# A change to a kernel

A Trainium2 kernel in raw Bass for eight cores. Each change is traced through the code before it is run; then its result is given, and at the end why.

## The inputs

From the reference program:

~~~python
kernel_name = 'mk_seq_preln_d1_jaxref_1024_be196f'
def setup_inputs(seed: int = 0):
    np.random.seed(seed)
    _w = jnp.asarray
    def _L0_attn_setup():
        import jax, jax.numpy as jnp
        import numpy as np
        B, T, E = (2, 2048, 1024)
        H, DH = (16, 64)
        DKV = 256
        DR = 32
        def _rope(x):
            d = x.shape[-1]
            t = x.shape[-2]
            half = d // 2
            inv = 1.0 / 10000.0 ** (jnp.arange(half, dtype=jnp.float32) / half)
            ang = jnp.arange(t, dtype=jnp.float32)[:, None] * inv[None, :]
            cos, sin = (jnp.cos(ang), jnp.sin(ang))
            x1, x2 = (x[..., :half], x[..., half:])
            return jnp.concatenate([x1 * cos - x2 * sin, x2 * cos + x1 * sin], axis=-1)
        key = jax.random.key(seed)
        ks = jax.random.split(key, 9)
        s = 0.02
        return {'x': jax.random.normal(ks[0], (B, T, E), dtype=jnp.float32), 'Wq': jax.random.normal(ks[1], (E, H * DH), dtype=jnp.float32) * s, 'Wqr': jax.random.normal(ks[2], (E, H * DR), dtype=jnp.float32) * s, 'Wkr': jax.random.normal(ks[3], (E, DR), dtype=jnp.float32) * s, 'Wkvd': jax.random.normal(ks[4], (E, DKV), dtype=jnp.float32) * s, 'Wku': jax.random.normal(ks[5], (DKV, H * DH), dtype=jnp.float32) * s, 'Wvu': jax.random.normal(ks[6], (DKV, H * DH), dtype=jnp.float32) * s, 'Wo': jax.random.normal(ks[7], (E, E), dtype=jnp.float32) * s, 'lobo_log': jnp.zeros((H,), dtype=jnp.float32)}
    _L0_attn_in = _L0_attn_setup()
    def _L0_ffn_setup():
        import jax, jax.numpy as jnp
        import numpy as np
        HIDDEN = 1024
        INNER = 4096
        def _weight_quant(w):
            scale = 1.0 / jnp.clip(jnp.mean(jnp.abs(w)), 1e-05)
            wq = jnp.clip(jnp.round(w * scale), -1.0, 1.0) / scale
            return w + jax.lax.stop_gradient(wq - w)
        def _act_quant(x):
            scale = 127.0 / jnp.clip(jnp.max(jnp.abs(x), axis=-1, keepdims=True), 1e-05)
            xq = jnp.clip(jnp.round(x * scale), -128.0, 127.0) / scale
            return x + jax.lax.stop_gradient(xq - x)
        def _bitlinear(x, w):
            return jnp.einsum('bsi,oi->bso', _act_quant(x), _weight_quant(w))
        key = jax.random.key(seed)
        k0, k1, k2, k3 = jax.random.split(key, 4)
        x = jax.random.normal(k0, (4, 2048, HIDDEN), dtype=jnp.float32)
        w_gate = jax.random.normal(k1, (INNER, HIDDEN), dtype=jnp.float32) / np.sqrt(HIDDEN)
        w_up = jax.random.normal(k2, (INNER, HIDDEN), dtype=jnp.float32) / np.sqrt(HIDDEN)
        w_down = jax.random.normal(k3, (HIDDEN, INNER), dtype=jnp.float32) / np.sqrt(INNER)
        return {'x': x, 'w_gate': w_gate, 'w_up': w_up, 'w_down': w_down}
    _L0_ffn_in = _L0_ffn_setup()
    _d = {
        "L0_attn_x": _L0_attn_in["x"],
        "L0_attn_Wq": _L0_attn_in["Wq"],
        "L0_attn_Wqr": _L0_attn_in["Wqr"],
        "L0_attn_Wkr": _L0_attn_in["Wkr"],
        "L0_attn_Wkvd": _L0_attn_in["Wkvd"],
        "L0_attn_Wku": _L0_attn_in["Wku"],
        "L0_attn_Wvu": _L0_attn_in["Wvu"],
        "L0_attn_Wo": _L0_attn_in["Wo"],
        "L0_attn_lobo_log": _L0_attn_in["lobo_log"],
        "L0_ffn_w_gate": _L0_ffn_in["w_gate"],
        "L0_ffn_w_up": _L0_ffn_in["w_up"],
        "L0_ffn_w_down": _L0_ffn_in["w_down"],
    }
    _x0 = _d["L0_attn_x"]
    _d["L0_attn_x"] = jax.random.normal(jax.random.fold_in(jax.random.key(seed), 1), (16, 2048, 1024), dtype=_x0.dtype)
    del _x0
    return _d
~~~

## The kernel

This version passes the check below. Parts that the changes do not touch are left out, as marked.

~~~python
import math
from contextlib import ExitStack
import numpy as np
import ml_dtypes
import concourse.bass as bass
import concourse.mybir as mybir
from concourse.bass_utils import run_bass_kernel_spmd
# ... lines 8 to 13 stand in the diff
NCORE = 8
SEQ = 2
T = 2048
E = 1024
H, DH, DR, DKV = 16, 64, 32, 256
INNER = 4096
NST = 16
# ... lines 21 to 26 stand in the diff
    c["c_ident"] = np.eye(128, dtype=ml_dtypes.bfloat16)
    r = np.arange(128)
    c["c_maskA"] = np.where(r[None, :] <= r[:, None], 0.0, NEG).astype(np.float32)
    c["c_maskT"] = np.where(r[:, None] <= r[None, :], 1.0, 0.0).astype(
# ... lines 31 to 41 stand in the diff
    cos, sin = np.cos(ang), np.sin(ang)
    blk32_cos = np.concatenate([cos, cos], axis=1)
    blk32_sin = np.concatenate([sin, sin], axis=1)
    c["c_cosq"] = np.tile(blk32_cos * SCALE, (1, H)).astype(np.float32)
# ... lines 46 to 49 left out
def build_program():
# ... lines 51 to 65 left out
    din("wgT", [E, INNER], F32)
    din("wuT", [E, INNER], F32)
    din("wdT", [INNER, E], F32)
# ... lines 69 to 78 stand in the diff
        din(name, arr_shape, dt)
    out_d = nc.dram_tensor("out", [SEQ, T, E], F32, kind="ExternalOutput").ap()
    attn_scr = nc.dram_tensor("attn_scr", [SEQ, NST, 128, E], F32,
                              kind="Internal").ap()
    x2_scr = nc.dram_tensor("x2_scr", [SEQ, NST, 128, E], F32,
# ... lines 84 to 91 stand in the diff
        return scope.enter_context(nc.psum_tensor(name, shape, dtype))
    def sem(name):
        return ctx.enter_context(nc.semaphore(name))
    def need(eng, s, n):
        if n > 0:
            eng.wait_ge(s, n)
    c_ident = sb("sb_c_ident", [128, 128], BF16)
    c_maskA = sb("sb_c_maskA", [128, 128], F32)
# ... lines 100 to 108 stand in the diff
    st = sb("st", [128, 16], F32)
    st2 = sb("st2", [128, 16], F32)
    Cbc = sb("Cbc", [128, 256], F32)
    C256 = sb("C256", [1, 256], BF16)
    a127 = sb("a127", [128, NTILE], F32)
# ... lines 114 to 124 stand in the diff
            self.n = 0
        def count(self, inst):
            self.n += 1
            return inst.then_inc(self.s, 1)
        def settle(self, eng):
            if self.n:
                eng.wait_ge(self.s, self.n)
    vown = Own("vector_done")
    const_in = sem("const_in")
# ... lines 134 to 137 left out
    with nc.Block() as blk:
        @blk.sync
        def _(sync):
# ... lines 141 to 161 stand in the diff
                    lb_row[0:1, h:h + 1]).then_inc(c256_done, 1)
            vector.wait_ge(cbc_ps, 1)
            vector.tensor_copy(out=Cbc[:], in_=psS[:, 0:256]).then_inc(
                cbc_done, 1)
        @blk.tensor
        def _(tensor):
            tensor.wait_ge(c256_done, H)
            tensor.matmul(out=psS[:, 0:256], lhsT=c_onesrow[0:1, 0:128],
                          rhs=C256[0:1, 0:256], start=True,
                          stop=True).then_inc(cbc_ps, 1)
# ... lines 172 to 178 left out
    def ln_scalar_square(scalar, L, src, g):
        scalar.activation(out=scr[:], in_=src, func=AF.Square,
                          accum_out=st[:, 1:2]).then_inc(L.sq, 1)
# ... lines 182 to 185 left out
    def ln_vector(vector, L, src, dst, g):
        vown.settle(vector)
        vown.count(vector.reduce_sum(out=st[:, 0:1], in_=src, axis=AX.X))
# ... lines 189 to 196 left out
        vector.scalar_tensor_tensor(
            out=st[:, 5:6], in0=st[:, 3:4], scalar=EPS, in1=st[:, 4:5],
            op0=ALU.add, op1=ALU.subtract).then_inc(L.var, 1)
# ... lines 200 to 210 left out
    def transpose8(tensor, src, rows=128, n=8, width=128, p0=0):
        last = None
        for f in range(n):
            last = tensor.transpose(
                out=psT[p0:p0 + width, 128 * f:128 * f + 128],
                in_=src[:, width * f:width * f + width], identity=c_ident[:])
        return last
# ... lines 218 to 224 left out
        done = 0
# ... lines 226 to 229 left out
    def w_load(sync, W, src_d, kdim, ndim, stg, cols):
        for off, c, k0, kk in w_pieces(kdim, ndim, cols):
            need(sync, W.piece_done, W.n)
            sync.dma_start(
                out=stg[:, 0:c].rearrange("p (k n) -> p k n", k=kk),
                in_=src_d.rearrange("(k p) n -> p k n", p=128)[
                    :, k0:k0 + kk, :]).then_inc(W.piece_in, 16)
            W.n += 1
    def w_convert(vector, W, dst, kdim, ndim, stg, cols):
        for off, c, k0, kk in w_pieces(kdim, ndim, cols):
            W.m += 1
            vector.wait_ge(W.piece_in, 16 * W.m)
            vector.tensor_copy(out=dst[:, off:off + c],
                               in_=stg[:, 0:c]).then_inc(W.piece_done, 1)
# ... lines 244 to 274 left out
        sc = ExitStack()
# ... lines 276 to 279 left out
        stg = sb("stg_%d" % s, [128, 2048], F32, sc)
# ... lines 281 to 303 left out
            def _(scalar):
                for i in range(NST):
                    g = NST * s + i
                    scalar.wait_ge(La.x_in, 16 * (g + 1))
                    need(scalar, a_kr, g)
                    ln_scalar_square(scalar, La, x_st[:], g)
                    ln_scalar_root(scalar, La, g)
# ... lines 311 to 446 left out
        sc = ExitStack()
        wqsb = sb("wq_%d" % s, [128, 8 * E], BF16, sc)
        stg = sb("stgq_%d" % s, [128, 2048], F32, sc)
        with nc.Block() as blk:
            @blk.sync
            def _(sync):
                w_load(sync, Wb, d["wq"], 8, E, stg, 2048)
                for i in range(NST):
                    g = NST * s + i
                    need(sync, Lb.h, g)
                    sync.dma_start(out=x_st[:],
                                   in_=d["x"][s, 128 * i:128 * i + 128, :]
                                   ).then_inc(Lb.x_in, 16)
            @blk.scalar
            def _(scalar):
                for i in range(NST):
                    g = NST * s + i
                    scalar.wait_ge(Lb.x_in, 16 * (g + 1))
                    ln_scalar_square(scalar, Lb, x_st[:], g)
                    ln_scalar_root(scalar, Lb, g)
# ... lines 467 to 521 left out
    def stage_qr(s):
        sc = ExitStack()
        wqrsb = sb("wqr_%d" % s, [128, 8 * 512], BF16, sc)
        stg = sb("stgr_%d" % s, [128, 2048], F32, sc)
        cq = sb("cq_%d" % s, [128, 512], F32, sc)
        sq = sb("sq_%d" % s, [128, 512], F32, sc)
        with nc.Block() as blk:
# ... lines 529 to 545 left out
            def _(scalar):
                for i in range(NST):
                    g = NST * s + i
                    scalar.wait_ge(Lc.x_in, 16 * (g + 1))
                    need(scalar, c_r, g)
                    ln_scalar_square(scalar, Lc, x_st[:], g)
                    ln_scalar_root(scalar, Lc, g)
            @blk.vector
            def _(vector):
# ... lines 555 to 561 left out
                for i in range(NST):
# ... lines 563 to 568 left out
                    vector.tensor_copy(out=hfm[:], in_=psT[:]).then_inc(
# ... lines 570 to 586 left out
                    vector.tensor_tensor(
                        qb3[:, :, 1, :], t13[:, :, 1, :], m23,
                        ALU.add).then_inc(c_r, 1)
# ... lines 590 to 598 left out
            def _(tensor):
                tensor.wait_ge(Wc.piece_done, Wc.m)
                for i in range(NST):
# ... lines 602 to 607 left out
                    for k in range(8):
                        mm = tensor.matmul(
# ... lines 610 to 613 left out
                    mm.then_inc(c_r_ps, 1)
# ... lines 615 to 618 left out
                                   width=32, p0=64).then_inc(c_rT_ps, 1)
# ... lines 620 to 629 stand in the diff
                    for i in range(NST):
# ... lines 631 to 633 left out
                        for c in range((ki + 511) // 512):
                            w = min(512, ki - 512 * c)
                            mm = tensor.matmul(
# ... lines 637 to 642 left out
                        mm.then_inc(s_ps, 1)
            @blk.vector
            def _(vector):
                for h in range(H):
                    for i in range(NST):
# ... lines 648 to 654 left out
                        if i == 0:
                            vown.settle(vector)
                            vector.reduce_max(
                                out=m_all[:, col:col + 1], in_=scr[:, 0:128],
                                axis=AX.X).then_inc(s_max, 1)
                            continue
                        vown.count(vector.reduce_max(
                            out=st2[:, 0:1], in_=psA[:, 0:128 * i],
                            axis=AX.X))
# ... lines 664 to 667 left out
                        vector.tensor_tensor(
                            m_all[:, col:col + 1], st2[:, 0:1], st2[:, 1:2],
                            ALU.max).then_inc(s_max, 1)
                vector.wait_ge(em_done, s + 1)
                vector.tensor_tensor(CEm_all[:], Em_all[:], Cbc[:],
# ... lines 673 to 678 stand in the diff
        sc.close()
# ... lines 680 to 688 left out
    def stage_pv(s):
        sc = ExitStack()
        psB = pst("psB_%d" % s, [128, 1024], F32, sc)
        psPV = pst("psPV_%d" % s, [128, 1024], F32, sc)
        with nc.Block() as blk:
            @blk.tensor
            def _(tensor):
                nd = 256 * s
                for u, h, HF, j in units(s):
# ... lines 698 to 719 left out
                    mm.then_inc(b_ps, 1)
# ... lines 721 to 737 left out
                    mm.then_inc(p_used, 1)
# ... lines 739 to 758 left out
            def _(gpsimd):
                for u, h, HF, j in units(s):
                    if 128 * j < 1024 * HF:
                        continue
                    a = 128 * j - 1024 * HF
                    gpsimd.wait_ge(p_exp, u + 1)
                    need(gpsimd, p_used, u)
                    gpsimd.tensor_tensor(mdiag[:], probsT[:, a:a + 128],
                                         c_maskT[:],
                                         ALU.mult).then_inc(p_diag, 1)
# ... lines 769 to 811 left out
    d_aT_ps, d_aT = sem("d_aT_ps"), sem("d_aT")
# ... lines 813 to 819 stand in the diff
    apb = sb("apb", [128, E], BF16, sc)
# ... lines 821 to 830 left out
    with nc.Block() as blk:
        @blk.sync
        def _(sync):
            sync.dma_start(out=a_cb128[:],
                           in_=d["c_b128t"][:, 0:E]).then_inc(d_c, 16)
            sync.dma_start(out=a_czt[:], in_=d["c_zt"]).then_inc(d_c, 16)
# ... lines 837 to 842 stand in the diff
                need(sync, d_x2, t)
                sync.dma_start(out=x_st[:],
                               in_=d["x"][s, 128 * i:128 * i + 128, :]
                               ).then_inc(Ld.x_in, 16)
        @blk.scalar
        def _(scalar):
            for t in range(NTILE):
                s, i = divmod(t, NST)
                scalar.wait_ge(d_x2, t + 1)
                scalar.dma_start(out=x2_scr[s, i], in_=x2_sb[:]).then_inc(
# ... lines 853 to 856 left out
                scalar.dma_start(
                    out=xq_scr[t].rearrange("c p n -> p c n"),
                    in_=xqfm[:].rearrange("p (c n) -> p c n", c=8)).then_inc(
                        d_xq_out, 16)
            scalar.wait_ge(d_x2_out, 16 * NTILE)
# ... lines 862 to 867 stand in the diff
                vector.wait_ge(d_ap_in, 16 * (t + 1))
# ... lines 869 to 871 left out
                vector.tensor_copy(out=afm[:], in_=psT[:]).then_inc(d_aT, 1)
# ... lines 873 to 875 left out
                vector.tensor_tensor(x2_sb[:], psP[:], x_st[:],
                                     ALU.add).then_inc(d_x2, 1)
# ... lines 878 to 880 left out
                vown.count(vector.tensor_reduce(
                    out=st[:, 10:11], in_=h2_sb[:], axis=AX.X, op=ALU.max,
                    apply_absolute_value=True))
# ... lines 884 to 901 left out
                vown.count(vector.tensor_tensor(lt_sb[:], u_sb[:], i_sb[:],
                                                ALU.is_lt))
                vown.settle(vector)
                need(vector, d_xqT_ps, t)
# ... lines 906 to 916 stand in the diff
                need(tensor, d_xqT, t)
# ... lines 918 to 920 left out
                for k in range(8):
                    for n in range(2):
                        mm = tensor.matmul(
# ... lines 924 to 927 left out
                mm.then_inc(d_o_ps, 1)
# ... lines 929 to 1237 stand in the diff
    f32 = lambda a: np.ascontiguousarray(np.asarray(a, dtype=np.float32))
# ... lines 1239 to 1255 left out
def kernel(**inputs):
    nc, _ = build_program()
# ... lines 1258 to 1261 left out
~~~

## The check

Each version is built for the chip and then run in the instruction-level simulator with its race detector on. The run must end, and the outputs must be finite and agree with the reference within bounds. A version can fail by a data race, a semaphore race, a deadlock, NaN or inf, wrong values, a read of memory that it has not written, or a refusal by the build. The simulator fills memory that was never written with NaN and refuses most reads of bytes that still belong to an earlier tile.

## Change 1, to the kernel above

~~~diff
--- before.py
+++ after.py
@@ -8,6 +8,7 @@
 F32 = mybir.dt.float32
 BF16 = mybir.dt.bfloat16
 I32 = mybir.dt.int32
+FP8 = mybir.dt.float8e4
 AF = mybir.ActivationFunctionType
 ALU = mybir.AluOpType
 AX = mybir.AxisListType
@@ -21,6 +22,7 @@
 NTILE = SEQ * NST
 SCALE = 1.0 / math.sqrt(DH + DR)
 EPS = 1e-5
+MAGIC = 1.5 * 2.0 ** 23
 NEG = -1.0e30
 def host_constants():
     c = {}
@@ -31,11 +33,10 @@
         ml_dtypes.bfloat16)
     c["c_ones16"] = np.ones((128, 16), dtype=np.float32)
     c["c_onesrow"] = np.ones((1, 512), dtype=ml_dtypes.bfloat16)
-    c["c_onesrowf"] = np.ones((1, 128), dtype=np.float32)
+    c["c_onesf"] = np.ones((128, 128), dtype=np.float32)
     c["c_zrow"] = np.zeros((1, 128), dtype=ml_dtypes.bfloat16)
     c["c_b128t"] = np.full((128, 2048), 128.5, dtype=np.float32)
     c["c_zt"] = np.zeros((128, 1024), dtype=np.float32)
-    c["c_identf"] = np.eye(128, dtype=np.float32)
     half = DR // 2
     inv = 1.0 / (10000.0 ** (np.arange(half, dtype=np.float64) / half))
     ang = np.arange(T, dtype=np.float64)[:, None] * inv[None, :]
@@ -69,10 +70,9 @@
     for name, arr_shape, dt in (
         ("c_ident", [128, 128], BF16), ("c_maskA", [128, 128], F32),
         ("c_maskT", [128, 128], BF16), ("c_ones16", [128, 16], F32),
-        ("c_onesrow", [1, 512], BF16), ("c_onesrowf", [1, 128], F32),
+        ("c_onesrow", [1, 512], BF16), ("c_onesf", [128, 128], F32),
         ("c_zrow", [1, 128], BF16),
         ("c_b128t", [128, 2048], F32), ("c_zt", [128, 1024], F32),
-        ("c_identf", [128, 128], F32),
         ("c_cosq", [T, H * DR], F32), ("c_sinq", [T, H * DR], F32),
         ("c_cosk", [T, DR], F32), ("c_sink", [T, DR], F32),
     ):
@@ -84,8 +84,6 @@
                             kind="Internal").ap()
     xq_scr = nc.dram_tensor("xq_scr", [NTILE, 8, 128, 128], BF16,
                             kind="Internal").ap()
-    gup_scr = nc.dram_tensor("gup_scr", [NTILE, 32, 128, 128], BF16,
-                             kind="Internal").ap()
     def sb(name, shape, dtype, scope=ctx):
         return scope.enter_context(nc.sbuf_tensor(name, shape, dtype))
     def pst(name, shape, dtype, scope=ctx):
@@ -100,9 +98,8 @@
     c_maskT = sb("sb_c_maskT", [128, 128], BF16)
     c_ones16 = sb("sb_c_ones16", [128, 16], F32)
     c_onesrow = sb("sb_c_onesrow", [1, 512], BF16)
-    c_onesrowf = sb("sb_c_onesrowf", [1, 128], F32)
+    c_onesf = sb("sb_c_onesf", [128, 128], F32)
     c_zrow = sb("sb_c_zrow", [1, 128], BF16)
-    c_identf = sb("sb_c_identf", [128, 128], F32)
     lb_row = sb("lb_row", [1, 32], F32)
     x_st = sb("x_st", [128, E], F32)
     scr = sb("scr", [128, E], F32)
@@ -114,11 +111,16 @@
     fg_all = sb("fg_all", [128, NTILE], F32)
     fu_all = sb("fu_all", [128, NTILE], F32)
     fd_all = sb("fd_all", [128, NTILE], F32)
-    swbc = {w: sb("swbc_" + w, [128, 1], F32) for w in ("g", "u", "dn")}
-    mwbc = {w: sb("mwbc_" + w, [128, 1], F32) for w in ("g", "u", "dn")}
-    psP = pst("psP", [128, 1024], F32)
-    psS = pst("psS", [128, 512], F32)
-    psT = pst("psT", [128, 1024], BF16)
+    accb = sb("accb", [128, 24], F32)
+    prow = sb("prow", [128, 4], F32)
+    mw = sb("mw", [128, 4], F32)
+    thr = sb("thr", [128, 4], F32)
+    nthr = sb("nthr", [128, 4], F32)
+    nmw = sb("nmw", [128, 4], F32)
+    early = ExitStack()
+    psP = pst("psP", [128, 1024], F32, early)
+    psS = pst("psS", [128, 512], F32, early)
+    psT = pst("psT", [128, 1024], BF16, early)
     class Own:
         def __init__(self, name):
             self.s = sem(name)
@@ -141,21 +143,20 @@
             for name, buf in (("c_ident", c_ident), ("c_maskA", c_maskA),
                               ("c_maskT", c_maskT), ("c_ones16", c_ones16),
                               ("c_onesrow", c_onesrow),
-                              ("c_onesrowf", c_onesrowf), ("c_zrow", c_zrow),
-                              ("c_identf", c_identf)):
+                              ("c_onesf", c_onesf), ("c_zrow", c_zrow)):
                 sync.dma_start(out=buf[:], in_=d[name]).then_inc(const_in, 16)
             sync.dma_start(out=lb_row[0:1, 16:32], in_=d["lobo"]).then_inc(
                 const_in, 16)
-            sync.wait_ge(const_in, 16 * 9)
+            sync.wait_ge(const_in, 16 * 8)
         @blk.scalar
         def _(scalar):
-            scalar.wait_ge(const_in, 16 * 9)
+            scalar.wait_ge(const_in, 16 * 8)
             scalar.activation(out=lb_row[0:1, 0:16], in_=lb_row[0:1, 16:32],
                               func=AF.Exp).then_inc(lobo_exp, 1)
         @blk.vector
         def _(vector):
             vector.wait_ge(lobo_exp, 1)
-            vector.wait_ge(const_in, 16 * 9)
+            vector.wait_ge(const_in, 16 * 8)
             for h in range(H):
                 vector.tensor_scalar_mul(
                     C256[0:1, 16 * h:16 * h + 16], c_onesrow[0:1, 0:16],
@@ -620,10 +621,28 @@
         sc.close()
     s_ps, s_max = sem("s_ps"), sem("s_max")
     em_done, cem_done = sem("em_done"), sem("cem_done")
+    w_in, w_abs = sem("w_abs_in"), sem("w_abs_done")
+    def weight_piece(c):
+        name, k = (("wgT", "wuT", "wdT")[c // 8], c % 8)
+        w3 = d[name].rearrange("(k p) n -> p k n", p=128)
+        if name == "wdT":
+            return w3[:, 4 * k:4 * k + 4, :]
+        return w3[:, k:k + 1, :]
     def stage_max(s):
         sc = ExitStack()
         psA = pst("psA_%d" % s, [128, 2048], F32, sc)
+        if s == 0:
+            wst = sb("wst", [128, 4096], F32, sc)
         with nc.Block() as blk:
+            @blk.sync
+            def _(sync):
+                if s == 0:
+                    for c in range(24):
+                        need(sync, w_abs, c)
+                        sync.dma_start(
+                            out=wst[:].rearrange(
+                                "p (k n) -> p k n", k=(4 if c >= 16 else 1)),
+                            in_=weight_piece(c)).then_inc(w_in, 16)
             @blk.tensor
             def _(tensor):
                 for h in range(H):
@@ -673,6 +692,12 @@
                                      ALU.mult).then_inc(cem_done, 1)
             @blk.scalar
             def _(scalar):
+                if s == 0:
+                    for c in range(24):
+                        scalar.wait_ge(w_in, 16 * (c + 1))
+                        scalar.activation(
+                            out=wst[:], in_=wst[:], func=AF.Abs,
+                            accum_out=accb[:, c:c + 1]).then_inc(w_abs, 1)
                 scalar.wait_ge(s_max, 256 * (s + 1))
                 scalar.activation(out=Em_all[:], in_=m_all[:],
                                   func=AF.Exp).then_inc(em_done, 1)
@@ -813,7 +838,40 @@
     d_o_ps, d_x2, d_x2_out = sem("d_o_ps"), sem("d_x2"), sem("d_x2_out")
     d_xq, d_xqT_ps, d_xqT = sem("d_xq"), sem("d_xqT_ps"), sem("d_xqT")
     d_xq_out = sem("d_xq_out")
+    t_in, t_free, t_done = sem("t_in"), sem("t_free"), sem("t_done")
+    t_row, t_sum, t_thr = sem("t_row"), sem("t_sum"), sem("t_thr")
+    NRING = 6
+    ffn = ExitStack()
+    w8g = sb("w8g", [128, 8 * INNER], FP8, ffn)
+    w8u = sb("w8u", [128, 8 * INNER], FP8, ffn)
+    w8d = sb("w8d", [128, 32 * E], FP8, ffn)
     sc = ExitStack()
+    wring = sb("wring", [128, NRING * 1024], F32, sc)
+    above = sb("above", [128, 1024], BF16, sc)
+    def ternary_sync(sync, pc):
+        wi, a = divmod(pc, 32)
+        src = d[("wgT", "wuT", "wdT")[wi]]
+        k0, off = divmod(1024 * a, src.shape[1])
+        need(sync, t_done, pc - NRING + 1)
+        r = 1024 * (pc % NRING)
+        sync.dma_start(
+            out=wring[:, r:r + 1024],
+            in_=src.rearrange("(k p) n -> p k n", p=128)[
+                :, k0, off:off + 1024]).then_inc(t_in, 16)
+    def ternary_vector(vector, pc):
+        wi, a = divmod(pc, 32)
+        r = 1024 * (pc % NRING)
+        vector.wait_ge(t_in, 16 * (pc + 1))
+        need(vector, t_done, pc)
+        vector.tensor_scalar(out=above[:], in0=wring[:, r:r + 1024],
+                             scalar1=thr[:, wi:wi + 1], scalar2=None,
+                             op0=ALU.is_gt).then_inc(t_free, 1)
+        vector.wait_ge(t_free, pc + 1)
+        vector.scalar_tensor_tensor(
+            out=(w8g, w8u, w8d)[wi][:, 1024 * a:1024 * (a + 1)],
+            in0=wring[:, r:r + 1024], scalar=nthr[:, wi:wi + 1],
+            in1=above[:], op0=ALU.is_lt, op1=ALU.subtract,
+            saturate=False).then_inc(t_done, 1)
     wosb = sb("wo_sb", [128, 8 * E], BF16, sc)
     stg = sb("stg_o", [128, 2048], F32, sc)
     ap_ld = sb("ap_ld", [128, E], F32, sc)
@@ -837,6 +895,8 @@
             w_load(sync, Wd, d["wo"], 8, E, stg, 2048)
             for t in range(NTILE):
                 s, i = divmod(t, NST)
+                for pc in range(3 * t, 3 * t + 3):
+                    ternary_sync(sync, pc)
                 need(sync, d_ap, t)
                 sync.dma_start(out=ap_ld[:], in_=attn_scr[s, i]).then_inc(
                     d_ap_in, 16)
@@ -862,6 +922,22 @@
             scalar.wait_ge(d_xq_out, 16 * NTILE)
         @blk.vector
         def _(vector):
+            for wi in range(3):
+                t = vector.tensor_reduce(
+                    out=prow[:, wi:wi + 1], in_=accb[:, 8 * wi:8 * wi + 8],
+                    axis=AX.X, op=ALU.add)
+                t.then_inc(t_row, 1)
+            vector.wait_ge(t_sum, 1)
+            vown.count(vector.tensor_scalar(
+                out=mw[:, 0:3], in0=psS[:, 0:3], scalar1=1.0 / (INNER * E),
+                scalar2=EPS, op0=ALU.mult, op1=ALU.max))
+            vown.settle(vector)
+            vown.count(vector.tensor_scalar_mul(thr[:, 0:3], mw[:, 0:3], 0.5))
+            vown.count(vector.tensor_scalar_mul(nthr[:, 0:3], mw[:, 0:3],
+                                                -0.5))
+            vown.count(vector.tensor_scalar_mul(nmw[:, 0:3], mw[:, 0:3],
+                                                -1.0))
+            vown.settle(vector)
             w_convert(vector, Wd, wosb, 8, E, stg, 2048)
             vector.wait_ge(d_c, 32)
             for t in range(NTILE):
@@ -906,11 +982,21 @@
                 vector.scalar_tensor_tensor(
                     out=xq_sb[:], in0=i_sb[:], scalar=128.0, in1=lt_sb[:],
                     op0=ALU.subtract, op1=ALU.subtract).then_inc(d_xq, 1)
+                for pc in range(3 * t, 3 * t + 3):
+                    ternary_vector(vector, pc)
                 vector.wait_ge(d_xqT_ps, t + 1)
                 need(vector, d_xq_out, 16 * t)
                 vector.tensor_copy(out=xqfm[:], in_=psT[:]).then_inc(d_xqT, 1)
+            for f, wi in ((fg_all, 0), (fu_all, 1)):
+                vown.count(vector.tensor_scalar(
+                    out=f[:], in0=a127[:],
+                    scalar1=(nmw if wi == 0 else mw)[:, wi:wi + 1],
+                    scalar2=None, op0=ALU.mult))
         @blk.tensor
         def _(tensor):
+            tensor.wait_ge(t_row, 3)
+            tensor.matmul(out=psS[:, 0:3], lhsT=c_onesf[:], rhs=prow[:, 0:3],
+                          start=True, stop=True).then_inc(t_sum, 1)
             tensor.wait_ge(Wd.piece_done, Wd.m)
             for t in range(NTILE):
                 tensor.wait_ge(d_ap, t + 1)
@@ -929,309 +1015,168 @@
                 tensor.wait_ge(d_xq, t + 1)
                 transpose8(tensor, xq_sb).then_inc(d_xqT_ps, 1)
     sc.close()
-    e_in, e_acc = sem("e_in"), sem("e_acc")
-    e_row, e_rowT, e_sc, e_bc, e_mw = (sem("e_row"), sem("e_rowT"),
-                                       sem("e_scale"), sem("e_bcast"),
-                                       sem("e_mw"))
-    sc = ExitStack()
-    stg = sb("stg_s", [128, 4096], F32, sc)
-    accb = sb("accb", [128, 64], F32, sc)
-    prow = sb("prow", [128, 16], F32, sc)
-    names = (("g", "wgT"), ("u", "wuT"), ("dn", "wdT"))
+    early.close()
+    f_xq_in, f_x2_in = sem("f_xq_in"), sem("f_x2_in")
+    f_g_ps, f_u_ps = sem("f_g_ps"), sem("f_u_ps")
+    f_gate, f_gup, f_q = sem("f_gate"), sem("f_gup"), sem("f_gupq")
+    f_gT_ps, f_gT = sem("f_gT_ps"), sem("f_gT")
+    f_d_ps, f_o, f_out = sem("f_d_ps"), sem("f_o"), sem("f_out")
+    xq2 = [sb("xq2_%d" % b, [128, E], BF16, ffn) for b in range(2)]
+    gates = [sb("gates_%d" % b, [128, 1024], F32, ffn) for b in range(2)]
+    gup = sb("gup", [128, INNER], F32, ffn)
+    gupq = sb("gupq", [128, INNER], BF16, ffn)
+    gqT = sb("gqT", [128, INNER], BF16, ffn)
+    x2b = [sb("x2b_%d" % b, [128, E], F32, ffn) for b in range(2)]
+    osb = [sb("osb_%d" % b, [128, E], F32, ffn) for b in range(2)]
+    mx = sb("mx", [128, 16], F32, ffn)
+    psG = pst("psG", [128, 1024], F32, ffn)
+    psU = pst("psU", [128, 1024], F32, ffn)
+    psD = pst("psD", [128, 1024], F32, ffn)
+    psGT = [pst("psGT_%d" % b, [128, 1024], BF16, ffn) for b in range(2)]
     with nc.Block() as blk:
         @blk.sync
         def _(sync):
-            for wi, (wname, src) in enumerate(names):
-                w3 = d[src].rearrange("(k p) n -> p k n", p=128)
-                for c in range(8):
-                    need(sync, e_acc, 8 * wi + c)
-                    if wname == "dn":
-                        sync.dma_start(
-                            out=stg[:].rearrange("p (k n) -> p k n", k=4),
-                            in_=w3[:, 4 * c:4 * c + 4, :]).then_inc(e_in, 16)
-                    else:
-                        sync.dma_start(
-                            out=stg[:].rearrange("p (k n) -> p k n", k=1),
-                            in_=w3[:, c:c + 1, :]).then_inc(e_in, 16)
+            for t in range(NTILE + 1):
+                if t < NTILE:
+                    s, i = divmod(t, NST)
+                    need(sync, f_u_ps, 4 * (t - 1))
+                    sync.dma_start(
+                        out=xq2[t % 2][:].rearrange("p (c n) -> p c n", c=8),
+                        in_=xq_scr[t].rearrange("c p n -> p c n")).then_inc(
+                            f_xq_in, 16)
+                    need(sync, f_o, t - 1)
+                    sync.dma_start(out=x2b[t % 2][:],
+                                   in_=x2_scr[s, i]).then_inc(f_x2_in, 16)
+                if t > 1:
+                    s, i = divmod(t - 2, NST)
+                    sync.wait_ge(f_o, t - 1)
+                    sync.dma_start(out=out_d[s, 128 * i:128 * i + 128, :],
+                                   in_=osb[t % 2][:]).then_inc(f_out, 16)
+            sync.wait_ge(f_o, NTILE)
+            sync.dma_start(out=out_d[SEQ - 1, T - 128:T, :],
+                           in_=osb[(NTILE - 1) % 2][:]).then_inc(f_out, 16)
+            sync.wait_ge(f_out, 16 * NTILE)
+        @blk.tensor
+        def _(tensor):
+            for t in range(NTILE + 1):
+                if t < NTILE:
+                    tensor.wait_ge(f_xq_in, 16 * (t + 1))
+                for Q in range(4):
+                    u = 4 * t + Q
+                    if t < NTILE:
+                        for ps, wsb, free, done in (
+                                (psG, w8g, f_gate, f_g_ps),
+                                (psU, w8u, f_gup, f_u_ps)):
+                            need(tensor, free, u)
+                            for k in range(8):
+                                for n in range(2):
+                                    a = INNER * k + 1024 * Q + 512 * n
+                                    mm = tensor.matmul(
+                                        out=ps[:, 512 * n:512 * (n + 1)],
+                                        lhsT=xq2[t % 2][:, 128 * k:
+                                                        128 * k + 128],
+                                        rhs=wsb[:, a:a + 512],
+                                        start=(k == 0), stop=(k == 7))
+                            mm.then_inc(done, 1)
+                    if t > 0:
+                        v = u - 4
+                        tensor.wait_ge(f_q, v + 1)
+                        need(tensor, f_gT, v - 1)
+                        for f in range(8):
+                            a = 1024 * Q + 128 * f
+                            mm = tensor.transpose(
+                                out=psGT[v % 2][:, 128 * f:128 * f + 128],
+                                in_=gupq[:, a:a + 128], identity=c_ident[:])
+                        mm.then_inc(f_gT_ps, 1)
+                if t > 0:
+                    tensor.wait_ge(f_gT, 4 * t)
+                    need(tensor, f_o, t - 1)
+                    for k in range(32):
+                        for n in range(2):
+                            a = E * k + 512 * n
+                            mm = tensor.matmul(
+                                out=psD[:, 512 * n:512 * (n + 1)],
+                                lhsT=gqT[:, 128 * k:128 * k + 128],
+                                rhs=w8d[:, a:a + 512],
+                                start=(k == 0), stop=(k == 31))
+                    mm.then_inc(f_d_ps, 1)
+        @blk.scalar
+        def _(scalar):
+            for t in range(NTILE + 1):
+                for Q in range(4):
+                    u = 4 * t + Q
+                    if t < NTILE:
+                        scalar.wait_ge(f_g_ps, u + 1)
+                        need(scalar, f_gup, u - 1)
+                        scalar.activation(
+                            out=gates[u % 2][:], in_=psG[:], func=AF.Silu,
+                            scale=fg_all[:, t:t + 1]).then_inc(f_gate, 1)
+                    if t > 0:
+                        v = u - 4
+                        scalar.wait_ge(f_gT_ps, v + 1)
+                        need(scalar, f_d_ps, t - 1)
+                        scalar.copy(
+                            out=gqT[:, 1024 * Q:1024 * (Q + 1)],
+                            in_=psGT[v % 2][:]).then_inc(f_gT, 1)
         @blk.vector
         def _(vector):
-            for wi, (wname, src) in enumerate(names):
-                for c in range(8):
-                    vector.wait_ge(e_in, 16 * (8 * wi + c + 1))
-                    vector.tensor_reduce(
-                        out=accb[:, 8 * c:8 * c + 8],
-                        in_=stg[:].rearrange("p (g n) -> p g n", g=8),
-                        axis=AX.X, op=ALU.add,
-                        apply_absolute_value=True).then_inc(e_acc, 1)
-                vector.wait_ge(e_acc, 8 * (wi + 1))
-                vown.settle(vector)
-                vector.tensor_reduce(out=prow[:, 0:1], in_=accb[:], axis=AX.X,
-                                     op=ALU.add).then_inc(e_row, 1)
-                vector.wait_ge(e_rowT, wi + 1)
-                vown.count(vector.tensor_reduce(
-                    out=prow[0:1, 0:8],
-                    in_=psS[0:1, 0:128].rearrange("p (g n) -> p g n", g=8),
-                    axis=AX.X, op=ALU.add))
-                vown.settle(vector)
-                vown.count(vector.tensor_reduce(
-                    out=st2[0:1, 0:1], in_=prow[0:1, 0:8], axis=AX.X,
-                    op=ALU.add))
-                vown.settle(vector)
-                vown.count(vector.tensor_scalar_mul(
-                    st2[0:1, 2:3], st2[0:1, 0:1], 1.0 / (INNER * E)))
-                vown.settle(vector)
-                vown.count(vector.tensor_scalar_max(st2[0:1, 3:4],
-                                                    st2[0:1, 2:3], EPS))
-                vown.settle(vector)
-                vector.reciprocal(st2[0:1, 4:5],
-                                  st2[0:1, 3:4]).then_inc(e_sc, 1)
-                for x, dst in enumerate((mwbc[wname], swbc[wname])):
-                    vector.wait_ge(e_bc, 2 * wi + x + 1)
-                    vector.tensor_copy(out=dst[:],
-                                       in_=psS[:, 4:5]).then_inc(e_mw, 1)
-            vector.wait_ge(e_mw, 6)
-            for f, wname in ((fg_all, "g"), (fu_all, "u")):
-                vown.count(vector.tensor_scalar(
-                    out=f[:], in0=a127[:], scalar1=mwbc[wname][:, 0:1],
-                    scalar2=None, op0=ALU.mult))
-        @blk.tensor
-        def _(tensor):
-            for wi in range(3):
-                tensor.wait_ge(e_row, wi + 1)
-                need(tensor, e_mw, 2 * wi)
-                tensor.transpose(out=psS[0:1, 0:128], in_=prow[:, 0:1],
-                                 identity=c_identf[:]).then_inc(e_rowT, 1)
-                tensor.wait_ge(e_sc, wi + 1)
-                for x in range(2):
-                    need(tensor, e_mw, 2 * wi + x)
-                    tensor.matmul(out=psS[:, 4:5], lhsT=c_onesrowf[0:1, :],
-                                  rhs=st2[0:1, 3 + x:4 + x], start=True,
-                                  stop=True).then_inc(e_bc, 1)
-    sc.close()
-    q_in, q_u2, q_piece = sem("q_in"), sem("q_u2"), sem("q_piece")
-    def quant_sync(sync, src_d, base):
-        src3 = src_d.rearrange("(k p) n -> p k n", p=128)
-        ndim = src_d.shape[1]
-        for pc in range(32):
-            need(sync, q_u2, base + pc)
-            k0, off = divmod(1024 * pc, ndim)
-            sync.dma_start(out=stg3[:, 0:1024],
-                           in_=src3[:, k0, off:off + 1024]).then_inc(q_in, 16)
-    def quant_vector(vector, wname, dst_of, base):
-        for pc in range(32):
-            vector.wait_ge(q_in, 16 * (base + pc + 1))
-            need(vector, q_piece, base + pc)
-            vector.tensor_scalar(out=u2[:], in0=stg3[:, 0:1024],
-                                 scalar1=swbc[wname][:, 0:1], scalar2=None,
-                                 op0=ALU.mult).then_inc(q_u2, 1)
-            vector.wait_ge(q_u2, base + pc + 1)
-            vown.count(vector.tensor_scalar(out=lt2[:], in0=u2[:], scalar1=0.5,
-                                            scalar2=None, op0=ALU.is_gt))
-            vown.count(vector.tensor_scalar(out=i2[:].bitcast(F32), in0=u2[:],
-                                            scalar1=-0.5, scalar2=None,
-                                            op0=ALU.is_lt))
-            vown.settle(vector)
-            vector.tensor_tensor(dst_of(1024 * pc), lt2[:],
-                                 i2[:].bitcast(F32),
-                                 ALU.subtract).then_inc(q_piece, 1)
-    f_c, f_xq_in = sem("f_const_in"), sem("f_xq_in")
-    f_g_ps, f_u_ps = sem("f_g_ps"), sem("f_u_ps")
-    f_gate, f_gup, f_q = sem("f_gate"), sem("f_gup"), sem("f_gupq")
-    f_gT_ps, f_gT, f_out = sem("f_gT_ps"), sem("f_gT"), sem("f_gup_out")
-    sc = ExitStack()
-    wqg = sb("wqg", [128, 8 * INNER], BF16, sc)
-    wqu = sb("wqu", [128, 8 * INNER], BF16, sc)
-    u2 = sb("u2", [128, 1024], F32, sc)
-    i2 = sb("i2", [128, 1024], I32, sc)
-    lt2 = sb("lt2", [128, 1024], F32, sc)
-    cb128 = sb("cb128_b", [128, 1024], F32, sc)
-    czt = sb("czt_b", [128, 1024], F32, sc)
-    stg3 = sb("stg3", [128, 1024], F32, sc)
-    xqfm2 = sb("xqfm2", [128, E], BF16, sc)
-    gates = sb("gates", [128, 1024], F32, sc)
-    gup = sb("gup", [128, INNER], F32, sc)
-    gupq = sb("gupq", [128, INNER], BF16, sc)
-    gqf = sb("gqf", [128, 1024], BF16, sc)
-    psU = pst("psU", [128, 1024], F32, sc)
-    psG = pst("psG", [128, 1024], F32, sc)
-    with nc.Block() as blk:
-        @blk.sync
-        def _(sync):
-            sync.dma_start(out=cb128[:],
-                           in_=d["c_b128t"][:, 0:1024]).then_inc(f_c, 16)
-            sync.dma_start(out=czt[:], in_=d["c_zt"]).then_inc(f_c, 16)
-            quant_sync(sync, d["wgT"], 0)
-            quant_sync(sync, d["wuT"], 32)
-            for t in range(NTILE):
-                need(sync, f_u_ps, 4 * t)
-                sync.dma_start(
-                    out=xqfm2[:].rearrange("p (c n) -> p c n", c=8),
-                    in_=xq_scr[t].rearrange("c p n -> p c n")).then_inc(
-                        f_xq_in, 16)
-        @blk.tensor
-        def _(tensor):
-            tensor.wait_ge(q_piece, 64)
-            for t in range(NTILE):
-                tensor.wait_ge(f_xq_in, 16 * (t + 1))
-                for Q in range(4):
-                    u = 4 * t + Q
-                    for ps, wsb, free, done in ((psG, wqg, f_gate, f_g_ps),
-                                                (psU, wqu, f_gup, f_u_ps)):
-                        need(tensor, free, u)
-                        for k in range(8):
-                            for n in range(2):
-                                a = INNER * k + 1024 * Q + 512 * n
-                                mm = tensor.matmul(
-                                    out=ps[:, 512 * n:512 * (n + 1)],
-                                    lhsT=xqfm2[:, 128 * k:128 * k + 128],
-                                    rhs=wsb[:, a:a + 512],
-                                    start=(k == 0), stop=(k == 7))
-                        mm.then_inc(done, 1)
-                for r in range(4):
-                    tensor.wait_ge(f_q, 4 * t + r + 1)
-                    need(tensor, f_gT, 4 * t + r)
-                    transpose8(tensor, gupq[:, 1024 * r:1024 * (r + 1)]
-                               ).then_inc(f_gT_ps, 1)
-        @blk.scalar
-        def _(scalar):
-            for t in range(NTILE):
-                for Q in range(4):
-                    u = 4 * t + Q
-                    scalar.wait_ge(f_g_ps, u + 1)
-                    need(scalar, f_gup, u)
-                    scalar.activation(out=gates[:], in_=psG[:], func=AF.Silu,
-                                      scale=fg_all[:, t:t + 1]).then_inc(
-                                          f_gate, 1)
-                for r in range(4):
-                    scalar.wait_ge(f_gT, 4 * t + r + 1)
-                    scalar.dma_start(
-                        out=gup_scr[t, 8 * r:8 * r + 8].rearrange(
-                            "c p n -> p c n"),
-                        in_=gqf[:].rearrange("p (c n) -> p c n", c=8)
-                    ).then_inc(f_out, 16)
-            scalar.wait_ge(f_out, 16 * 4 * NTILE)
-        @blk.vector
-        def _(vector):
-            vector.wait_ge(f_c, 32)
-            quant_vector(vector, "g", lambda a: wqg[:, a:a + 1024], 0)
-            quant_vector(vector, "u", lambda a: wqu[:, a:a + 1024], 32)
-            vector.wait_ge(q_piece, 64)
-            for t in range(NTILE):
-                for Q in range(4):
-                    u = 4 * t + Q
-                    vector.wait_ge(f_u_ps, u + 1)
-                    vector.wait_ge(f_gate, u + 1)
+            for t in range(NTILE + 1):
+                if t < NTILE:
+                    for Q in range(4):
+                        u = 4 * t + Q
+                        q4 = slice(1024 * Q, 1024 * (Q + 1))
+                        vector.wait_ge(f_gate, u + 1)
+                        vector.wait_ge(f_u_ps, u + 1)
+                        vown.settle(vector)
+                        vector.tensor_tensor(gup[:, q4], psU[:],
+                                             gates[u % 2][:],
+                                             ALU.mult).then_inc(f_gup, 1)
+                        vector.wait_ge(f_gup, u + 1)
+                        vown.count(vector.tensor_reduce(
+                            out=mx[:, Q:Q + 1], in_=gup[:, q4], axis=AX.X,
+                            op=ALU.max, apply_absolute_value=True))
+                    vown.settle(vector)
+                    vown.count(vector.tensor_reduce(
+                        out=mx[:, 4:5], in_=mx[:, 0:4], axis=AX.X,
+                        op=ALU.max))
+                    vown.settle(vector)
+                    vown.count(vector.tensor_scalar(
+                        out=mx[:, 5:6], in0=mx[:, 4:5],
+                        scalar1=fu_all[:, t:t + 1], scalar2=EPS,
+                        op0=ALU.mult, op1=ALU.max))
+                    vown.settle(vector)
+                    vown.count(vector.reciprocal(mx[:, 6:7], mx[:, 5:6]))
+                    vown.count(vector.tensor_scalar(
+                        out=fd_all[:, t:t + 1], in0=mx[:, 5:6],
+                        scalar1=mw[:, 2:3], scalar2=1.0 / 127.0,
+                        op0=ALU.mult, op1=ALU.mult))
+                    vown.settle(vector)
+                    vown.count(vector.tensor_scalar(
+                        out=mx[:, 7:8], in0=mx[:, 6:7],
+                        scalar1=fu_all[:, t:t + 1], scalar2=127.0,
+                        op0=ALU.mult, op1=ALU.mult))
+                    vown.settle(vector)
+                    need(vector, f_gT_ps, 4 * t)
+                    for Q in range(4):
+                        q4 = slice(1024 * Q, 1024 * (Q + 1))
+                        vown.count(vector.tensor_scalar(
+                            out=gup[:, q4], in0=gup[:, q4],
+                            scalar1=mx[:, 7:8], scalar2=MAGIC, op0=ALU.mult,
+                            op1=ALU.add))
+                        vown.settle(vector)
+                        vector.tensor_scalar(
+                            out=gupq[:, q4], in0=gup[:, q4], scalar1=MAGIC,
+                            scalar2=None, op0=ALU.subtract).then_inc(f_q, 1)
+                if t > 0:
+                    vector.wait_ge(f_d_ps, t)
+                    vector.wait_ge(f_x2_in, 16 * t)
+                    need(vector, f_out, 16 * (t - 2))
+                    vown.settle(vector)
                     vector.scalar_tensor_tensor(
-                        out=gup[:, 1024 * Q:1024 * (Q + 1)], in0=psU[:],
-                        scalar=fu_all[:, t:t + 1], in1=gates[:],
-                        op0=ALU.mult, op1=ALU.mult).then_inc(f_gup, 1)
-                    vector.wait_ge(f_gup, u + 1)
-                    vown.count(vector.tensor_reduce(
-                        out=st2[:, Q:Q + 1],
-                        in_=gup[:, 1024 * Q:1024 * (Q + 1)], axis=AX.X,
-                        op=ALU.max, apply_absolute_value=True))
-                vown.settle(vector)
-                vown.count(vector.tensor_reduce(out=st2[:, 4:5],
-                                                in_=st2[:, 0:4], axis=AX.X,
-                                                op=ALU.max))
-                vown.settle(vector)
-                vown.count(vector.tensor_scalar_max(st2[:, 5:6], st2[:, 4:5],
-                                                    EPS))
-                vown.settle(vector)
-                vown.count(vector.reciprocal(st2[:, 6:7], st2[:, 5:6]))
-                vown.settle(vector)
-                vown.count(vector.tensor_scalar_mul(st2[:, 7:8], st2[:, 6:7],
-                                                    127.0))
-                vown.count(vector.tensor_scalar_mul(st2[:, 9:10], st2[:, 5:6],
-                                                    1.0 / 127.0))
-                vown.settle(vector)
-                vown.count(vector.tensor_scalar(
-                    out=fd_all[:, t:t + 1], in0=st2[:, 9:10],
-                    scalar1=mwbc["dn"][:, 0:1], scalar2=None, op0=ALU.mult))
-                for Q in range(4):
-                    vown.settle(vector)
-                    need(vector, f_q, 4 * t + Q)
-                    vown.count(vector.scalar_tensor_tensor(
-                        out=u2[:], in0=gup[:, 1024 * Q:1024 * (Q + 1)],
-                        scalar=st2[:, 7:8], in1=cb128[:], op0=ALU.mult,
-                        op1=ALU.add))
-                    vown.settle(vector)
-                    vown.count(vector.tensor_tensor(i2[:], u2[:], czt[:],
-                                                    ALU.add))
-                    vown.settle(vector)
-                    vown.count(vector.tensor_tensor(lt2[:], u2[:], i2[:],
-                                                    ALU.is_lt))
-                    vown.settle(vector)
-                    need(vector, f_gT_ps, 4 * (t - 1) + Q + 1)
-                    vector.scalar_tensor_tensor(
-                        out=gupq[:, 1024 * Q:1024 * (Q + 1)], in0=i2[:],
-                        scalar=128.0, in1=lt2[:], op0=ALU.subtract,
-                        op1=ALU.subtract).then_inc(f_q, 1)
-                for r in range(4):
-                    vector.wait_ge(f_gT_ps, 4 * t + r + 1)
-                    need(vector, f_out, 16 * (4 * t + r))
-                    vector.tensor_copy(out=gqf[:], in_=psT[:]).then_inc(
-                        f_gT, 1)
-    sc.close()
-    h_in, h_x2_in = sem("h_gup_in"), sem("h_x2_in")
-    h_ps, h_o, h_out = sem("h_ps"), sem("h_o"), sem("h_out")
-    sc = ExitStack()
-    wqd = sb("wqd", [128, 32 * E], BF16, sc)
-    u2 = sb("u2b", [128, 1024], F32, sc)
-    i2 = sb("i2b", [128, 1024], I32, sc)
-    lt2 = sb("lt2b", [128, 1024], F32, sc)
-    stg3 = sb("stg3b", [128, 1024], F32, sc)
-    gqfm = sb("gqfm", [128, INNER], BF16, sc)
-    x2b = sb("x2b", [128, E], F32, sc)
-    out_sb = sb("out_sb", [128, E], F32, sc)
-    with nc.Block() as blk:
-        @blk.sync
-        def _(sync):
-            quant_sync(sync, d["wdT"], 64)
-            for t in range(NTILE):
-                s, i = divmod(t, NST)
-                need(sync, h_ps, t)
-                sync.dma_start(
-                    out=gqfm[:].rearrange("p (c n) -> p c n", c=32),
-                    in_=gup_scr[t].rearrange("c p n -> p c n")).then_inc(
-                        h_in, 16)
-                need(sync, h_o, t)
-                sync.dma_start(out=x2b[:], in_=x2_scr[s, i]).then_inc(
-                    h_x2_in, 16)
-        @blk.tensor
-        def _(tensor):
-            tensor.wait_ge(q_piece, 96)
-            for t in range(NTILE):
-                tensor.wait_ge(h_in, 16 * (t + 1))
-                need(tensor, h_o, t)
-                for k in range(32):
-                    for n in range(2):
-                        a = E * k + 512 * n
-                        mm = tensor.matmul(
-                            out=psP[:, 512 * n:512 * (n + 1)],
-                            lhsT=gqfm[:, 128 * k:128 * k + 128],
-                            rhs=wqd[:, a:a + 512],
-                            start=(k == 0), stop=(k == 31))
-                mm.then_inc(h_ps, 1)
-        @blk.vector
-        def _(vector):
-            quant_vector(vector, "dn", lambda a: wqd[:, a:a + 1024], 64)
-            for t in range(NTILE):
-                vector.wait_ge(h_ps, t + 1)
-                vector.wait_ge(h_x2_in, 16 * (t + 1))
-                need(vector, h_out, 16 * t)
-                vector.scalar_tensor_tensor(
-                    out=out_sb[:], in0=psP[:], scalar=fd_all[:, t:t + 1],
-                    in1=x2b[:], op0=ALU.mult, op1=ALU.add).then_inc(h_o, 1)
-        @blk.scalar
-        def _(scalar):
-            for t in range(NTILE):
-                s, i = divmod(t, NST)
-                scalar.wait_ge(h_o, t + 1)
-                scalar.dma_start(out=out_d[s, 128 * i:128 * i + 128, :],
-                                 in_=out_sb[:]).then_inc(h_out, 16)
-            scalar.wait_ge(h_out, 16 * NTILE)
-    sc.close()
+                        out=osb[(t - 1) % 2][:], in0=psD[:],
+                        scalar=fd_all[:, t - 1:t], in1=x2b[(t - 1) % 2][:],
+                        op0=ALU.mult, op1=ALU.add).then_inc(f_o, 1)
+    ffn.close()
     ctx.close()
     return nc, {}
 def make_inputs(full_inputs, core):
~~~

### Trace

**1. Hunks in order.**
- Names and constants: FP8 and MAGIC added. `c_onesf` [128,128] F32 replaces `c_onesrowf` and `c_identf`. The constant count goes from 9 to 8. `gup_scr` is dropped.
- Globals: `accb`, `prow`, `mw`, `thr`, `nthr`, `nmw` added. `psP`, `psS`, `psT` move into the `early` stack.
- `stage_max`: for s == 0, 24 loads into `wst` and an Abs with `accum_out`, on semaphores `w_in` and `w_abs`.
- Wo stage: `w8g`, `w8u`, `w8d` (FP8), a six-slot `wring`, `above`, and semaphores `t_in`, `t_free`, `t_done`, `t_row`, `t_sum`, `t_thr`.
- The scale stage and both FFN stages become one FFN block with double buffers `xq2`, `gates`, `x2b`, `osb`, `psGT`.

**2. Constants.** Eight loads remain: seven named buffers plus `lobo`. `16 * 8` matches, and the wait asks for the total, so partial counts cannot satisfy it.

**3. Abs sums.** For c=0, sync needs nothing and loads. Scalar waits for 16, runs Abs in place and raises `w_abs` to 1. For c=1, `need(sync, w_abs, 1)` holds the load until that Abs is done. At c=23 the pattern is the same: one load in flight, and scalar waits for 384. For `wdT`, k runs 0 to 7, so 4k to 4k+4 covers 32 blocks; a piece is 4×1024 = 4096 columns. For `wgT` a piece is 1×4096. All 24 columns of `accb` are written before the Wo stage reads them. `need(sync, w_abs, c)` closes this one.

**4. Scale arithmetic.** Vector reduces three groups of eight into `prow`, with `t_row` reaching 3. Tensor waits for 3 and multiplies by all ones into `psS[:, 0:3]`, which gives the cross-partition sum on every partition. Vector waits `t_sum`, then builds `mw`, settles, then builds `thr`, `nthr`, `nmw` and settles. Only columns 0:3 are written and only they are read. Fp32 operands on both sides are consistent.

**5. Signs.** Is the ternary weight inverted by mistake? `ternary_vector` computes (w < -mw/2) - (w > mw/2), which is minus the ternary weight. Gate uses `nmw`, restoring its sign. Up uses `mw`, so `gup` is negated; down weights are negated too, and the two signs cancel. `mx[:,5]` is max|gup|·fu, floored at EPS; `mx[:,7]` is 127·fu/mx5. Adding and subtracting MAGIC rounds half to even, with magnitude at most 127. The values -1, 0, 1 are representable in FP8. The arithmetic agrees with the reference.

**6. PSUM and SBUF space.** In `stage_max`, psP 2 + psS 1 + psT 1 + psA 4 = 8 banks. In the FFN, psG 2 + psU 2 + psD 2 + psGT 2 = 8, after `early.close()`. SBUF in the Wo stage holds 96 KiB FP8, 24 ring, 2 above, 16 `wosb`, 8 `stg`, plus other buffers, some declared in left-out lines. The total cannot be formed, so it stays a small risk. The FFN needs 96+4+8+16+8+8+8+8 = 156 KiB plus globals, below the old gate/up stage. The Trainium skill does not say whether a matmul may pair bf16 with fp8; that too is left as a small risk.

**7. The ring's slots.** Sync runs `need(sync, t_done, pc - NRING + 1)`. For pc=6 this needs `t_done` 1, so piece 0 has left slot 0. For pc=95 it needs 90, so piece 89, the last user of slot 5, is done. Slot reuse is sound. `above` is protected by `need(vector, t_done, pc)`, and its read by `t_free`.

**8. The ring's arrival count.** Does the wait identify its piece? At t=0 sync issues pc 0, 1, 2 with needs of -5, -4, -3, all skipped. All three loads carry `.then_inc(t_in, 16)` on one semaphore. Vector then runs `vector.wait_ge(t_in, 16 * (pc + 1))`: for pc=0 it waits for 16, while the three loads together add 48. With the first loads at 10, 3 and 3 the sum is 16 and piece 0 has not landed. At t=1, pc 3 to 5 also skip the need; in the middle, pc=45 needs only `t_done` 40, so up to six pieces may again be issued and not yet done.

The Trainium skill's DMA page says that a DMA's engines finish independently, that completion is not FIFO per issuing engine, and that with two DMAs in flight on one semaphore the wait for the earlier can pass before it has landed; it asks for one semaphore per in-flight slot. Does another line order pc 1 after pc 0? The lines between the three `ternary_sync` calls hold no wait on `t_in`. On vector, `w_convert` precedes the tile loop and only delays the consumer: it waits for `Wd.piece_in`, which is another DMA's count. None of these lines closes this. Unless another wait covers these loads, the wait for 16 can be met by increments of different DMAs.

**9. FFN arrivals.** The same question for `f_xq_in`: iteration 0 loads `xq2[0]`; iteration 1 has `need(sync, f_u_ps, 0)`, skipped, so `xq2[1]` is issued at once. Tensor waits for 16 with 32 increments possible. `f_x2_in` is alike, since `need(sync, f_o, 0)` is skipped at t=1. So the pattern recurs in the FFN.

**10. FFN waits as a cycle.** Tensor at t=0 fills psG and psU for u=0..3, held by `f_gate` and `f_gup`. Vector raises `f_gup` to 4 and `f_q` to 4. At t=1, tensor does u=4, then transposes v=0 after `f_q` 1; scalar does its gate for u=4 and copies v=0 into `gqT`. Vector at t=1 needs `f_gT_ps` 4, reached after tensor's Q=3, which depends only on this tile's `f_gup`, already ahead on vector. Then `f_d_ps` 1 follows `f_gT` 4. At t=32 the transposes, copies, down matmul, `f_o` 32 and sync's last output stores remain. No cycle appears.

**11. FFN reuse.** `gates[u%2]` is guarded by `f_gup` u-1, `psGT` by `f_gT` v-1, `gqT` by `f_d_ps` t-1, `gupq` by `f_gT_ps` 4t, `xq2` by `f_u_ps` 4(t-1), and `x2b` by `f_o` t-1. Each names the last user exactly. `osb` waits `f_out` 16(t-2), and sync has no wait on `f_out` between outputs, so two stores can share that count as well.

**12. Weighing.** Arithmetic, banks, slot counts and progress hold. The certain structural departure is several DMAs in flight on one counted semaphore with intermediate thresholds: first `t_in` in the Wo stage, then `f_xq_in`, `f_x2_in` and possibly `f_out`. The data read behind it would follow as a race, but the ambiguous wait comes first. The main doubt is whether the detector treats loads of one queue as ordered; space and mixed operand types are lesser ones. A semaphore race on `t_in` is expected.

Verdict before the run: it fails with a semaphore race (chance of passing: 32 in 100).

### Result

The version failed with a semaphore race.

~~~text
SemaphoreRace: PE (I-32711) waits for semaphore $194 f_xq_in >= 16, which can be met by SP (I-32520) (incremented it to 16) and also by SP (I-32522) (incremented it to 32): on hardware the wait may pass after either.
~~~

## Trying a fix

Step 9 found it: PE's `f_xq_in >= 16` can be met by SP I-32520, which loads `xq2[0]`, or I-32522, which loads `xq2[1]` and brings the total to 32. Steps 8, 9 and 11 name the same pattern on `t_in`, `f_x2_in` and `f_out`; the patch gives each buffer slot its own semaphore.

~~~diff
--- before.py
+++ after.py
@@ -839,7 +839,8 @@
     d_xq, d_xqT_ps, d_xqT = sem("d_xq"), sem("d_xqT_ps"), sem("d_xqT")
     d_xq_out = sem("d_xq_out")
-    t_in, t_free, t_done = sem("t_in"), sem("t_free"), sem("t_done")
+    t_free, t_done = sem("t_free"), sem("t_done")
     t_row, t_sum, t_thr = sem("t_row"), sem("t_sum"), sem("t_thr")
     NRING = 6
+    t_in = [sem("t_in_%d" % b) for b in range(NRING)]
     ffn = ExitStack()
     w8g = sb("w8g", [128, 8 * INNER], FP8, ffn)
@@ -858,9 +859,9 @@
             out=wring[:, r:r + 1024],
             in_=src.rearrange("(k p) n -> p k n", p=128)[
-                :, k0, off:off + 1024]).then_inc(t_in, 16)
+                :, k0, off:off + 1024]).then_inc(t_in[pc % NRING], 16)
     def ternary_vector(vector, pc):
         wi, a = divmod(pc, 32)
         r = 1024 * (pc % NRING)
-        vector.wait_ge(t_in, 16 * (pc + 1))
+        vector.wait_ge(t_in[pc % NRING], 16 * (pc // NRING + 1))
         need(vector, t_done, pc)
         vector.tensor_scalar(out=above[:], in0=wring[:, r:r + 1024],
@@ -1017,9 +1018,11 @@
     sc.close()
     early.close()
-    f_xq_in, f_x2_in = sem("f_xq_in"), sem("f_x2_in")
+    f_xq_in = [sem("f_xq_in_%d" % b) for b in range(2)]
+    f_x2_in = [sem("f_x2_in_%d" % b) for b in range(2)]
     f_g_ps, f_u_ps = sem("f_g_ps"), sem("f_u_ps")
     f_gate, f_gup, f_q = sem("f_gate"), sem("f_gup"), sem("f_gupq")
     f_gT_ps, f_gT = sem("f_gT_ps"), sem("f_gT")
-    f_d_ps, f_o, f_out = sem("f_d_ps"), sem("f_o"), sem("f_out")
+    f_d_ps, f_o = sem("f_d_ps"), sem("f_o")
+    f_out = [sem("f_out_%d" % b) for b in range(2)]
     xq2 = [sb("xq2_%d" % b, [128, E], BF16, ffn) for b in range(2)]
     gates = [sb("gates_%d" % b, [128, 1024], F32, ffn) for b in range(2)]
@@ -1044,22 +1047,26 @@
                         out=xq2[t % 2][:].rearrange("p (c n) -> p c n", c=8),
                         in_=xq_scr[t].rearrange("c p n -> p c n")).then_inc(
-                            f_xq_in, 16)
+                            f_xq_in[t % 2], 16)
                     need(sync, f_o, t - 1)
                     sync.dma_start(out=x2b[t % 2][:],
-                                   in_=x2_scr[s, i]).then_inc(f_x2_in, 16)
+                                   in_=x2_scr[s, i]).then_inc(
+                                       f_x2_in[t % 2], 16)
                 if t > 1:
                     s, i = divmod(t - 2, NST)
                     sync.wait_ge(f_o, t - 1)
                     sync.dma_start(out=out_d[s, 128 * i:128 * i + 128, :],
-                                   in_=osb[t % 2][:]).then_inc(f_out, 16)
+                                   in_=osb[t % 2][:]).then_inc(
+                                       f_out[t % 2], 16)
             sync.wait_ge(f_o, NTILE)
             sync.dma_start(out=out_d[SEQ - 1, T - 128:T, :],
-                           in_=osb[(NTILE - 1) % 2][:]).then_inc(f_out, 16)
-            sync.wait_ge(f_out, 16 * NTILE)
+                           in_=osb[(NTILE - 1) % 2][:]).then_inc(
+                               f_out[(NTILE - 1) % 2], 16)
+            for b in range(2):
+                sync.wait_ge(f_out[b], 16 * (NTILE // 2))
         @blk.tensor
         def _(tensor):
             for t in range(NTILE + 1):
                 if t < NTILE:
-                    tensor.wait_ge(f_xq_in, 16 * (t + 1))
+                    tensor.wait_ge(f_xq_in[t % 2], 16 * (t // 2 + 1))
                 for Q in range(4):
                     u = 4 * t + Q
@@ -1170,6 +1177,7 @@
                 if t > 0:
                     vector.wait_ge(f_d_ps, t)
-                    vector.wait_ge(f_x2_in, 16 * t)
-                    need(vector, f_out, 16 * (t - 2))
+                    vector.wait_ge(f_x2_in[(t - 1) % 2],
+                                   16 * ((t - 1) // 2 + 1))
+                    need(vector, f_out[(t - 1) % 2], 16 * ((t - 1) // 2))
                     vown.settle(vector)
                     vector.scalar_tensor_tensor(
~~~

Each slot's next DMA is issued only after its previous arrival wait, through `t_done`, `f_u_ps` or `f_o`, so an uncounted increment follows the wait. Each parity of `f_out` ends at 256. Eight more semaphores are allocated; from $194 with eleven later names, 256 should not be exceeded. A hidden fault, such as the vector engine rewriting `gup` after unsettled `f_q` readers or wrong mixed-type values, remains the main risk, but a pass is likely. Chance of passing: 80 in 100.

The patched version passed the check.

The run confirms that semaphores per slot clear the reported race without a new fault; the patched version was not run on a chip. The patch cures it: each wait now counts one slot's DMAs, and the next DMA on that slot follows the wait. Six ring slots and the double buffers stay, at a price of eight semaphores. The hunks for `t_in`, `f_x2_in` and `f_out` were not tested alone. The forecast's worry over `gup` did not show.

## Why change 1 failed

What protected the load before the change was `need(sync, f_u_ps, 4 * t)`, which asked for 4 at t=1. Tensor raises those counts only after its own wait for the first load, so one load was in flight. The new need is 0 there, and the `x2b` need before it, at t=0, is `f_o` -1, so neither holds the second load back.

The deciding rule is on the Trainium skill's DMA page: with two DMAs in flight on one semaphore, the wait for the earlier can pass before it has landed; its advice is one semaphore per in-flight slot. A chip could therefore feed matmuls a partly stale `xq2[0]` (not run).

The trace in hindsight. The verdict was right, and step 9 decided it: "iteration 1 has `need(sync, f_u_ps, 0)`, skipped". Step 8 gave the rule.

Step 12 missed where it says "A semaphore race on `t_in` is expected": the message names `f_xq_in`. Why `t_in` was not named is not shown. The patched version splits its counts per slot.

Step 10 is too narrow where it says "depends only on this tile's `f_gup`": tensor's Q=3 also waits on `f_gate`, `f_q` and `f_gT`. Those waits form no cycle either, and the patched version, which keeps them, ran to its end.

The other counts recompute correctly: needs of 1, 40 and 90 in the ring, 156 KiB, 8 banks, the FFN reuse thresholds.

The doubt over loads of one queue is settled: the detector did not let SP's issue order excuse the two `xq2` loads. The patched version's pass settles the doubts about space and mixed bf16/fp8 operands, as far as the check goes. Step 6's space doubt rested on left-out lines.

To carry over. When a change double-buffers a DMA load and relaxes its reuse wait by one trip, check whether anything orders the next load after the consumer's wait on the first, or after the first load's own full count; if neither, and no other wait shows the consumer that the first load landed, a partial count on one shared semaphore no longer identifies which load landed.
